# A change to a kernel

A Trainium2 kernel in raw Bass. Each change is traced through the code before it is run; then its result is given, and at the end why.

## The inputs

The reference program's inputs, by name, type and shape:

~~~text
x: float32 [2, 512, 144]
cond_1152: float32 [2, 144]
L0_cond_W_qkv: float32 [144, 432]
L0_cond_b_qkv: float32 [432]
L0_cond_W_proj: float32 [144, 144]
L0_cond_b_proj: float32 [144]
L0_cond_W_fc1: float32 [144, 576]
L0_cond_b_fc1: float32 [576]
L0_cond_W_fc2: float32 [576, 144]
L0_cond_b_fc2: float32 [144]
L0_cond_W_ada: float32 [144, 864]
L0_cond_b_ada: float32 [864]
L1_cond_qkv_w: float32 [144, 432]
L1_cond_qkv_b: float32 [432]
L1_cond_proj_w: float32 [144, 144]
L1_cond_proj_b: float32 [144]
L1_cond_fc1_w: float32 [144, 576]
L1_cond_fc1_b: float32 [576]
L1_cond_fc2_w: float32 [576, 144]
L1_cond_fc2_b: float32 [144]
L1_cond_ada_w: float32 [144, 864]
L1_cond_ada_b: float32 [864]
L2_cond_P: float32 [144, 64]
L2_cond_W: float32 [2016, 144]
L2_cond_b: float32 [2016]
L3_cond_w_adaln: float32 [144, 864]
L3_cond_b_adaln: float32 [864]
L3_cond_w_qkv: float32 [144, 432]
L3_cond_b_qkv: float32 [432]
L3_cond_w_proj: float32 [144, 144]
L3_cond_b_proj: float32 [144]
L3_cond_w_gate: float32 [144, 4]
L3_cond_w1: float32 [4, 144, 576]
L3_cond_b1: float32 [4, 576]
L3_cond_w2: float32 [4, 576, 144]
L3_cond_b2: float32 [4, 144]
~~~

## The kernel

This version passes the check below. Parts that the changes do not touch are left out, as marked.

~~~python
from contextlib import ExitStack
import concourse.bass as bass
from concourse import mybir
from concourse.alu_op_type import AluOpType as ALU
F32 = mybir.dt.float32
F32R = mybir.dt.float32r
ACT = mybir.ActivationFunctionType
AX = mybir.AxisListType
RED = bass.bass_isa.ReduceOp
B, L, C = 2, 512, 144
T = B * L // 128
H, D = 16, 9
FF = 4 * C
E = 4
NL = 3
TAIL = C - 128
ROT = 64
GR = 4
NG = H // GR
EPS = 1e-6
MC = [(0, 128), (128, 128), (256, 128), (384, 128), (512, 64)]
QC, KC, VC, PC, W1C = 0, 512, 1024, 1184, 1328
COLS = [W1C + FF, W1C + FF, W1C + E * FF + E]
GC = W1C + E * FF
NSQ = 16
TAYLOR = 12
EXPM_BANK = 5
MASKS_ON_ACT = 3
SCORES_AFTER = 6
UNITS = 4 * B * NG
def unit_of(v):
    return divmod(v, 4) if 0 <= v < UNITS else None
ROW_PERIOD, ROW_AT, DOTS_AT, UPDATE_AT = 6, 2, 3, 5
ROWS_IN_ATTENTION = (8 * 16 - UPDATE_AT - 1) // ROW_PERIOD + 1
ROWS_IN_MLP = 6
HEADS_ROW = ROT - 2 * T - ROWS_IN_MLP
HEADS_END = HEADS_ROW + 2 * T
FIRST_ROWS = HEADS_ROW - ROWS_IN_ATTENTION - ROWS_IN_MLP
def row_steps(n, m, at=ROW_AT):
    step, off = divmod(m - at, ROW_PERIOD)
    return [FIRST_ROWS + step] if n == 0 and off == 0 and 0 <= step < ROWS_IN_ATTENTION else []
def mlp_step(n, b, m):
    first = [HEADS_ROW - ROWS_IN_MLP, HEADS_END, None][n]
    place = {(0, 2): 0, (0, 4): 1, (1, 2): 2, (1, 4): 3, (2, 0): 4, (2, 1): 5}.get((b, m))
    return [] if first is None or place is None else [first + place]
def expm_steps(j):
    each = -(-(TAYLOR + NSQ) // (T + 1))
    return range(each * j, min(each * (j + 1), TAYLOR + NSQ))
def build(nc, t, out):
    with ExitStack() as ctx:
        def sb(name, shape, dt=F32):
            return ctx.enter_context(nc.sbuf_tensor(name, shape, dt))
        def sem(name):
            return ctx.enter_context(nc.semaphore(name))
        psum = ctx.enter_context(nc.psum_tensor("psum", [128, 8, 512], F32))
# ... lines 56 to 70 left out
        Pb = ws[:, 4096:8192].rearrange("p (n s q) -> p n s q", n=4, s=2)
        mt = sb("mt", [128, 2, 512])
        nmx = sb("nmx", [128, 2, 16])
        mhi = sb("mhi", [128, 2, 16], F32R)
        oT = sb("oT", [128, 2, 512])
        tBf = oT[:].rearrange("p s q -> p (s q)")
        rden = sb("rden", [128, 16])
        G = sb("G", [128, B, 5, 512])
        Gf = G[:].rearrange("p b m q -> p (b m q)")
        adaA = [Gf[:, 2368 * s:2368 * s + 1184] for s in range(2)]
        adaB = [Gf[0:17, 2368 * s + 1184:2368 * s + 2368] for s in range(2)]
        skA, skB = ws[:, 0:4096], ws[0:17, 4096:8192]
        hq = Gf[:, 0:T * 3 * C].rearrange("p (t c) -> p t c", t=T)
        prod = [ws[:, k * H * H * D:(k + 1) * H * H * D] for k in range(3)]
        hden = ws[:, 6912:6912 + T * H].rearrange("p (t h) -> p t h", t=T)
        hmax = ws[:, 7040:7040 + 2 * H].rearrange("p (t h) -> p t h", t=2)
        tmp = sb("tmp", [128, 4, 2 * C])
        acc = tmp[:].rearrange("p n c -> p (n c)").rearrange("p (t c) -> p t c", c=C)
        WA = sb("WA", [128, COLS[2]])
        WB = sb("WB", [96, COLS[2]], F32R)
        W2 = sb("W2", [128, E, 5, C])
        WAs = [WA, sb("WA1", [128, COLS[1]]), WA]
        WBs = [WB, sb("WB1", [96, COLS[1]], F32R), WB]
        W2s = [W2, sb("W21", [128, 1, 5, C]), W2]
        spare = W2[:, 1:E].rearrange("p e m c -> p (e m c)")
        raws = [spare, spare, ws[:, 4096:8192]]
        cA = sb("cA", [128, 4, B])
        cB = sb("cB", [17, 4, B])
        srepA = sb("srepA", [128, B, 128])
        srepB = sb("srepB", [17, B, 128])
        mod = sb("mod", [128, NL, 4, 2, B])
        gates = sb("gates", [128, NL, B, 2 * C])
        stats = sb("stats", [128, T, 6])
        mv = sb("mv", [128, T, 2])
        rstd = sb("rstd", [128, T])
        vare = sb("vare", [128, T])
        power = sb("power", [128, T + 1])
        sgn = sb("sgn", [ROT, ROT])
        thr = sb("thr", [128, NSQ])
        eye2 = sb("eye2", [128, 2 * ROT])
        skew = sb("skew", [128, ROT])
        skp = sb("skp", [128, 2, ROT])
        n1 = sb("n1", [128, 2])
        sq = sb("sq", [128, 3, NSQ])
        Rm = sb("Rm", [128, 2, ROT])
        Rk = sb("Rk", [128, 2, ROT])
        QA = sb("QA", [128, 2, C])
        vrow = sb("vrow", [128, C])
        vsq = sb("vsq", [128, C])
        qs = sb("qs", [128, 8])
        junk = sb("junk", [128, 2, C])
        tiny = sb("tiny", [128, 1])
        dots = sb("dots", [128, 2])
        ucol = sb("ucol", [128, 2])
        UTx = sb("UTx", [128, 224])
        RU = sb("RU", [128, C])
        MA = sb("MA", [128, B, C])
        MB = sb("MB", [96, B, C], F32R)
        hS = tBf.rearrange("p (n h k) -> p n h k", n=4, h=H)
        hO = tmp[:].rearrange("p n c -> p (n c)").rearrange("p (t c) -> p t c", c=C)
        Rm_flat = Rm[:].rearrange("p s n -> p (s n)")
        Rk_flat = Rk[:].rearrange("p s n -> p (s n)")
        MBf = tmp[0:96, 0, :].rearrange("p (b c) -> p b c", b=B)
        lg = sb("lg", [128, T, E])
        m1 = sb("m1", [128, T])
        ahead, tied = (mt[:, k, 0:T * E * E].rearrange("p (t e f) -> p t e f", t=T, e=E) for k in range(2))
        cnt = sb("cnt", [128, 2, T, E])
        cw = sb("cw", [128, T, E])
        den = sb("den", [128, T])
        filled = [sem(f"bank{k}_filled") for k in range(8)]
        drained = [sem(f"bank{k}_drained") for k in range(8)]
        const_in = sem("const_in")
        ada_in = [sem(f"ada{n}_in") for n in range(NL)]
        wa_in = [sem(f"weights{n}_in") for n in range(NL)]
        raw_in = [sem(f"tail_weights{n}_in") for n in range(NL)]
        wb_high = sem("wb_high")
        skew_in = sem("skew_in")
        x_in = sem("x_in")
        sgn_in = sem("sgn_in")
        basis_in = sem("basis_in")
        preset = sem("preset")
        silu_exp = sem("silu_exp")
        silu_done = sem("silu_done")
        wb_done = sem("wb_done")
        xe_nat = sem("xe_nat")
        xe_dup = sem("xe_dup")
        tB_done = sem("tB_done")
        hi_done = sem("hi_done")
        km_act = sem("km_act")
        km_pool = sem("km_pool")
        mt_done = sem("mt_done")
        x_done = sem("x_done")
        x_final = sem("x_final")
        norm_max = sem("norm_max")
        rm_init = sem("rm_init")
        rm_less_one = sem("rm_less_one")
        rowsum = sem("rowsum")
        vrow_ready = sem("vrow_ready")
        dots_done = sem("dots_done")
        reflector_done = sem("reflector_done")
        basis_updated = sem("basis_updated")
        var_done = sem("var_done")
        rstd_done = sem("rstd_done")
        kept_done = sem("kept_done")
        ut_done = sem("ut_done")
        m_done = sem("m_done")
        lg_exp = sem("lg_exp")
        hprod_done = sem("hprod_done")
        hsum_done = sem("hsum_done")
        hs_done = sem("hs_done")
        hp_done = sem("hp_done")
        ho_done = sem("ho_done")
        head_norm = sem("head_norm")
        lg_ready = sem("lg_ready")
        stored = sem("stored")
        dve_step = sem("dve_step")
        pool_step = sem("pool_step")
        ada_h = [t[f"ada{n}"] for n in range(NL)]
        block = ctx.enter_context(nc.Block())
        use = {}
        uses = [0] * 8
        def full(eng, job):
            k, n = use[job]
            eng.wait_ge(filled[k], n)
            return psum[:, k, :]
        def empty(job):
            return drained[use[job][0]]
        def evacuated(eng, job):
            k, n = use[job]
            eng.wait_ge(drained[k], n)
        def by_quarters(ap, s):
            return ap.rearrange("p (v u a) -> p a u v", v=4, u=4) if s == 3 else ap
        def in_order(ap, s):
            return ap.rearrange("p (a u v) -> p a u v", u=4, v=4) if s == 3 else ap
        @block.tensor
        def _(pe):
            def claim(job, k):
                if uses[k]:
                    pe.wait_ge(drained[k], uses[k])
                uses[k] += 1
                use[job] = (k, uses[k])
                return psum[:, k, :]
            def tail_mm(o, lhsT, rhs, stop=True):
                return pe.matmul(o, lhsT, rhs, start=False, stop=stop)
            def ada_vectors(n, part):
                if part == 0:
                    pe.wait_ge(ada_in[n], 32)
                    claim(("ada", n), 6)
                o = psum[:, 6, :]
                for kind in (2 * part, 2 * part + 1):
                    for ab, (c0, m) in enumerate(((0, 128), (128, 96))):
                        at = (kind * 2 + ab) * B
                        c = kind * 224 + c0
                        pe.matmul(o[0:m, at:at + B], adaA[n % 2][:, c:c + m], cA[:, 3, :], start=True, stop=False)
                        last = tail_mm(o[0:m, at:at + B], adaB[n % 2][:, c:c + m], cB[:, 3, :])
                if part == 1:
                    last.then_inc(filled[6], 1)
            def gate_vectors(n):
                for b in range(B):
                    k = 6 - 2 * b
                    o = claim(("gate", n, b), k)
                    pe.matmul(o[:, 0:2 * C], srepA[:, b, :], adaA[n % 2][:, 896:1184], start=True, stop=False)
                    tail_mm(o[:, 0:2 * C], srepB[:, b, :], adaB[n % 2][:, 896:1184]).then_inc(filled[k], 1)
            def generators(part):
                if part == 0:
                    pe.wait_ge(skew_in, 32)
                    claim("skew", 5)
                o = psum[:, 5, :]
                for j in range(ROT // 8 * part, ROT // 8 * (part + 1)):
                    pe.matmul(o[0:ROT, 2 * j:2 * j + 2], skA[:, j * ROT:(j + 1) * ROT], cA[:, 3, :], start=True, stop=False)
                    last = tail_mm(o[0:ROT, 2 * j:2 * j + 2], skB[:, j * ROT:(j + 1) * ROT], cB[:, 3, :])
                if part == 7:
                    last.then_inc(filled[5], 1)
            def exponential(k):
                if k == 0:
                    pe.wait_ge(rm_init, 1)
                o = claim(("expm", k), EXPM_BANK)
                if k:
                    evacuated(pe, ("expm", k - 1))
                for b in range(B):
                    rows = slice(64 * b, 64 * b + 64)
                    for s in range(2):
                        left = skp[rows, s, :] if k < TAYLOR else Rm[rows, 1 - s, :]
                        last = pe.matmul(o[rows, s * ROT:(s + 1) * ROT], left, Rm[rows, s, :], start=True, stop=True)
                last.then_inc(filled[EXPM_BANK], 1)
            def reflect_row(i):
                if i:
                    pe.wait_ge(basis_updated, i)
                o = claim(("house", i), 7)
                pe.matmul(o[:, 0:C - i], ident[0:ROT, i:i + 1].broadcast_to([ROT, 128]), QA[0:ROT, 0, i:C],
                          start=True, stop=True).then_inc(filled[7], 1)
            def subspace_map():
                pe.wait_ge(basis_updated, ROT)
                o = claim("UT", 6)
                pe.transpose(o[0:ROT, 0:64], QA[64:128, 0, 0:ROT], ident[64:128, 64:128])
                pe.transpose(o[0:ROT, 64:C], QA[0:80, 1, 0:ROT], ident[0:80, 0:80]).then_inc(filled[6], 1)
                pe.wait_ge(ut_done, 1)
                pe.wait_ge(rm_less_one, 1)
                o = claim("RU", 6)
                for b in range(B):
                    rows = slice(64 * b, 64 * b + 64)
                    last = pe.matmul(o[rows, 0:C], Rm[rows, 1, :], UTx[rows, 0:C], start=True, stop=True)
                last.then_inc(filled[6], 1)
                evacuated(pe, "RU")
                for b in range(B):
                    o = claim(("MA", b), 6)
                    rows = slice(64 * b, 64 * b + 64)
                    pe.matmul(o[:, 0:C], UTx[rows, 0:128], RU[rows, :], start=True, stop=True)
                    pe.matmul(o[0:96, C:2 * C], UTx[rows, 128:224], RU[rows, :], start=True, stop=True).then_inc(filled[6], 1)
            pe.wait_ge(const_in, 16 * 7)
            pe.wait_ge(silu_done, 1)
            def to_features(s):
                for half in range(2):
                    pe.wait_ge(xe_dup, 2 * (2 * s + half + 1))
                    o = claim(("tA", s, half), 2 * half)
                    for j in range(4):
                        last = pe.transpose(o[:, j * 128:(j + 1) * 128], xe[:, 4 * half + j, 0:128], ident[:])
                    last.then_inc(filled[2 * half], 1)
                    o = claim(("tB", s, half), 2 * half + 1)
                    for j in range(4):
                        last = pe.transpose(o[0:96, j * 128:(j + 1) * 128], xe[:, 4 * half + j, 128:224], ident[:])
                    last.then_inc(filled[2 * half + 1], 1)
            for i in range(FIRST_ROWS):
                if i == 0:
                    pe.wait_ge(basis_in, 16)
                    pe.wait_ge(const_in, 16 * 7)
                reflect_row(i)
                if i == 0:
                    pe.wait_ge(silu_done, 1)
                if i < 2:
                    ada_vectors(0, i)
                if i == 2:
                    gate_vectors(0)
                if i == 3:
                    to_features(0)
                if 3 <= i < 11:
                    generators(i - 3)
                for n in (1, 2):
                    if i == 9 + 2 * n:
                        ada_vectors(n, 0)
                        ada_vectors(n, 1)
                    if i == 10 + 2 * n:
                        gate_vectors(n)
            def ready(s, half):
                evacuated(pe, ("tA", s, half))
                pe.wait_ge(tB_done, 2 * s + half + 1)
            def token_major(name, s, wa, wb, width, banks):
                for pair in range(T // 2):
                    if pair % 2 == 0:
                        ready(s, pair // 2)
                    k = banks[pair % len(banks)]
                    o = claim((*name, pair), k)
                    for j in range(2):
                        tok = slice((2 * pair + j) * 128, (2 * pair + j + 1) * 128)
                        pe.matmul(o[:, j * width:(j + 1) * width], tA[:, tok], wa(pair // 2), start=True, stop=False)
                        last = tail_mm(o[:, j * width:(j + 1) * width], tB[:, tok], wb(pair // 2))
                    last.then_inc(filled[k], 1)
            def st_mm(n, i, kb, half):
                if kb == 0 and half == 0:
                    evacuated(pe, ("mt", n, i))
                claim(("st", n, i, kb, half), 2 * half)
                for s in range(2):
                    last = pe.matmul(psum[:, 2 * half + s, :], km[:, i % 3, 2 * s + half, kb * 128:(kb + 1) * 128],
                                     q2[:, i % 2, :], start=True, stop=True)
                last.then_inc(filled[2 * half], 1)
            def pv_mm(n, i, kb):
                if kb == 0:
                    claim(("pv", n, i), 6)
                unit = ((n // 2 * 8 + i) * 4 + kb) * 2
                for pr in range(2):
                    evacuated(pe, ("st", n, i, kb, pr))
                for c in range(GR):
                    pr, s = c % 2, c // 2
                    last = pe.matmul(psum[32 * c:32 * c + 32, 6, :], Vh[:, (i // NG) * 4 + kb, (i % NG) * GR + c, :],
                                     Pb[:, (unit + pr) % 4, s, :], start=(kb == 0), stop=(kb == 3))
                if kb == 3:
                    last.then_inc(filled[6], 1)
            def mx_mm(n, i, qt, j):
                for c in ((0, 2, 1, 3)[j],):
                    k = 4 + j % 2
                    o = claim(("mx", n, i, qt, c), k)
                    pe.matmul(o, q1[:, i % 2, qt * 128:(qt + 1) * 128], km[:, i % 3, c, :],
                              start=True, stop=True).then_inc(filled[k], 1)
                    for step in row_steps(n, (i * 4 + qt) * 4 + j):
                        reflect_row(step)
            def mt_mm(n, i):
                pe.wait_ge(mt_done, 2 * (n // 2 * 8 + i + 1))
                o = claim(("mt", n, i), 7)
                for qt in range(4):
                    last = pe.transpose(o[:, qt * 128:(qt + 1) * 128], mt[:, i % 2, qt * 128:(qt + 1) * 128], ident[:])
                last.then_inc(filled[7], 1)
            def ot_mm(n, i):
                evacuated(pe, ("pv", n, i))
                o = claim(("ot", n, i), 7)
                for qt in range(4):
                    last = pe.transpose(o[:, qt * 128:(qt + 1) * 128], oT[:, i % 2, qt * 128:(qt + 1) * 128], ident[:])
                last.then_inc(filled[7], 1)
            def hidden(n, e, b, s):
                ready(s, b)
                for m, (c0, w) in enumerate(MC):
                    k = m % 4
                    o = claim(("f1", n, e, b, m), k)
                    c = W1C + e * FF + c0
                    pe.matmul(o[0:w, :], WAs[n][:, c:c + w], tA[:, b * L:(b + 1) * L], start=True, stop=False)
                    tail_mm(o[0:w, :], WBs[n][:, c:c + w], tB[:, b * L:(b + 1) * L]).then_inc(filled[k], 1)
                    for step in mlp_step(n, b, m):
                        reflect_row(step)
# ... lines 378 to 392 left out
            def qk_mm(n, s, i, part):
                b, g = divmod(i, NG)
                o = claim(("qk", n, i, part), 7)
                c = (QC, KC)[part] + g * 128
                pe.matmul(o, WAs[n][:, c:c + 128], tA[:, b * L:(b + 1) * L], start=True, stop=False)
                tail_mm(o, WBs[n][:, c:c + 128], tB[:, b * L:(b + 1) * L]).then_inc(filled[7], 1)
# ... lines 399 to 482 left out
        def _(sp):
            sp.dma_start(QA[:], t["aug"]).then_inc(basis_in, 16)
            for name, dst in (("ident", ident[:]), ("neg_lo", neg_lo[:]), ("silu_fix", silu_fix[:]), ("tri", tri[:]),
                              ("condA", cA[:, 0, :]), ("condB", cB[:, 0, :]), ("thr", thr[:])):
                sp.dma_start(dst, t[name]).then_inc(const_in, 16)
            def vectors(n):
                sp.dma_start(adaA[n % 2], ada_h[n][0:128, :]).then_inc(ada_in[n], 16)
                sp.dma_start(adaB[n % 2], ada_h[n][128:145, :]).then_inc(ada_in[n], 16)
            def weights(n):
                sp.dma_start(WAs[n][:, 0:COLS[n]], t[f"wa{n}"]).then_inc(wa_in[n], 16)
                ne = E if n == NL - 1 else 1
                if n == NL - 1:
                    sp.wait_ge(wb_done, 2)
                sp.dma_start(W2s[n][:, 0:ne, :, :], t[f"w2{n}"]).then_inc(wa_in[n], 16)
            def tail_weights(n):
                sp.dma_start(raws[n][0:96, 0:COLS[n]], t[f"wb{n}"]).then_inc(raw_in[n], 16)
# ... lines 499 to 502 left out
            for name, dst in (("sgn", sgn[:]), ("eye2", eye2[:])):
                sp.dma_start(dst, t[name]).then_inc(sgn_in, 16)
            tail_weights(0)
            weights(0)
            vectors(1)
            for b in range(B):
                evacuated(sp, ("gate", 0, b))
            vectors(2)
            sp.wait_ge(wb_done, 1)
            tail_weights(1)
            weights(1)
            sp.wait_ge(x_done, 8)
            weights(2)
            sp.wait_ge(head_norm, B)
            tail_weights(2)
            for pair in range(T // 2):
                sp.wait_ge(x_final, pair + 1)
                sp.dma_start(out.rearrange("(t p) c -> p t c", p=128)[:, 2 * pair:2 * pair + 2, :],
                             x[:, 2 * pair:2 * pair + 2, :]).then_inc(stored, 16)
            sp.wait_ge(stored, 16 * (T // 2))
        @block.vector
        def _(dve):
            steps = [0]
            def then(ins):
                steps[0] += 1
                ins.then_inc(dve_step, 1)
                dve.wait_ge(dve_step, steps[0])
            dve.memset(mt[:], 0.0).then_inc(preset, 1)
            dve.memset(xe[:], 0.0).then_inc(preset, 1)
            dve.wait_ge(preset, 2)
            for k in range(3):
                at = 128 + 32 * k + TAIL
                dve.memset(xe[:, :, at:at + 1], 1.0).then_inc(preset, 1)
            dve.memset(UTx[:], 0.0).then_inc(preset, 1)
            dve.memset(tiny[:], 1e-15)
            dve.memset(power[:, 0:T], -0.5).then_inc(preset, 1)
            dve.memset(power[:, T:T + 1], 0.5).then_inc(preset, 1)
            dve.wait_ge(preset, 8)
            dve.wait_ge(silu_exp, 2)
            dve.tensor_scalar(cA[:, 2, :], cA[:, 1, :], 1.0, None, ALU.add)
            then(dve.tensor_scalar(cB[:, 2, :], cB[:, 1, :], 1.0, None, ALU.add))
            dve.reciprocal(cA[:, 2, :], cA[:, 2, :])
            then(dve.reciprocal(cB[:, 2, :], cB[:, 2, :]))
            dve.tensor_tensor(cA[:, 3, :], cA[:, 0, :], cA[:, 2, :], ALU.mult)
            then(dve.tensor_tensor(cB[:, 2, :], cB[:, 0, :], cB[:, 2, :], ALU.mult))
            then(dve.tensor_scalar(cB[:, 3, :], cB[:, 2, :], silu_fix[:, 0:1], silu_fix[:, 1:2], ALU.mult, ALU.add))
            dve.tensor_copy(srepA[:], cA[:, 3, :].unsqueeze(2).broadcast_to([128, B, 128]))
            dve.tensor_copy(srepB[:], cB[:, 3, :].unsqueeze(2).broadcast_to([17, B, 128])).then_inc(silu_done, 1)
            def ada_vectors(n):
                v = full(dve, ("ada", n))[:, 0:16].rearrange("p (k a b) -> p k a b", k=4, a=2)
                for kind in range(4):
                    dve.tensor_scalar(mod[:, n, kind, 0, :], v[:, kind, 0, :], float(kind % 2), None, ALU.add)
                    ins = dve.tensor_scalar(mod[0:96, n, kind, 1, :], v[0:96, kind, 1, :], float(kind % 2), None, ALU.add)
                ins.then_inc(empty(("ada", n)), 1)
            def gate_vectors(n):
                for b in range(B):
                    o = full(dve, ("gate", n, b))
                    dve.tensor_copy(gates[:, n, b, :], o[:, 0:2 * C]).then_inc(empty(("gate", n, b)), 1)
            def generators():
                dve.wait_ge(sgn_in, 32)
                o = full(dve, "skew")
                for b in range(B):
                    ins = dve.tensor_tensor(skew[64 * b:64 * b + 64, :], o[0:ROT, b:2 * ROT:2], sgn[:], ALU.mult)
                ins.then_inc(empty("skew"), 1)
                evacuated(dve, "skew")
                dve.tensor_reduce(n1[:, 0:1], skew[:], AX.X, ALU.add, apply_absolute_value=True).then_inc(rowsum, 1)
            def exponential_start():
                dve.wait_ge(norm_max, 1)
                then(dve.tensor_tensor(sq[:, 0], n1[:, 1:2].broadcast_to([128, NSQ]), thr[:], ALU.is_gt))
                dve.tensor_scalar(sq[:, 1], sq[:, 0], -1.0, 1.0, ALU.mult, ALU.add)
                then(dve.tensor_scalar(sq[:, 2], sq[:, 0], -0.5, 1.0, ALU.mult, ALU.add))
                w = NSQ
                while w > 1:
                    w //= 2
                    then(dve.tensor_tensor(sq[:, 2, 0:w], sq[:, 2, 0:w], sq[:, 2, w:2 * w], ALU.mult))
                then(dve.tensor_scalar(skp[:, 1, :], skew[:], sq[:, 2, 0:1], None, ALU.mult))
                dve.tensor_scalar(skp[:, 0, :], skp[:, 1, :], -1.0, None, ALU.mult)
                dve.tensor_copy(Rm_flat, eye2[:]).then_inc(rm_init, 1)
            def exponential(k):
                job = ("expm", k)
                o = full(dve, job)[:, 0:2 * ROT]
                if k < TAYLOR:
                    dve.scalar_tensor_tensor(Rm_flat, o, 1.0 / (TAYLOR - k), eye2[:], ALU.mult, ALU.add).then_inc(empty(job), 1)
                else:
                    dve.wait_ge(kept_done, k - TAYLOR + 1)
                    dve.scalar_tensor_tensor(Rm_flat, o, sq[:, 0, k - TAYLOR:k - TAYLOR + 1], Rk_flat,
                                             ALU.mult, ALU.add).then_inc(empty(job), 1)
            def exponential_end():
                evacuated(dve, ("expm", TAYLOR + NSQ - 1))
                dve.tensor_tensor(Rm_flat, Rm_flat, eye2[:], ALU.subtract).then_inc(rm_less_one, 1)
            def reflect_dots(i):
                dve.wait_ge(vrow_ready, i + 1)
                if i:
                    dve.wait_ge(basis_updated, i)
                for c in range(2):
                    ins = dve.tensor_tensor_reduce(out=junk[:, c, i:C], in0=QA[:, c, i:C], in1=vrow[:, i:C], scale=1.0,
                                                   scalar=0.0, op0=ALU.mult, op1=ALU.add, accum_out=dots[:, c:c + 1])
                ins.then_inc(dots_done, 1)
            def reflect_update(i):
                dve.wait_ge(reflector_done, i + 1)
                beta, den = qs[:, 3:4], qs[:, 4:5]
                alpha = vrow[:, i:i + 1]
                then(dve.tensor_scalar(den, alpha, beta, qs[:, 0:1], ALU.mult, ALU.subtract))
                dve.tensor_scalar(alpha, alpha, beta, None, ALU.subtract)
                dve.reciprocal(den, den)
                then(dve.scalar_tensor_tensor(ucol[:], QA[:, :, i], beta, dots[:], ALU.mult, ALU.subtract))
                then(dve.tensor_scalar(ucol[:], ucol[:], den, -1.0, ALU.mult, ALU.mult))
                for c in range(2):
                    ins = dve.scalar_tensor_tensor(QA[:, c, i:C], vrow[:, i:C], ucol[:, c:c + 1], QA[:, c, i:C], ALU.mult, ALU.add)
                ins.then_inc(basis_updated, 1)
            def subspace_map():
                o = full(dve, "UT")
                dve.tensor_copy(UTx[0:64, 0:C], o[0:ROT, 0:C])
                dve.tensor_copy(UTx[64:128, 0:C], o[0:ROT, 0:C]).then_inc(empty("UT"), 1)
                evacuated(dve, "UT")
                for k in range(1, 3):
                    ins = dve.tensor_copy(UTx[:, 128 + 32 * k:128 + 32 * k + TAIL], UTx[:, 128:C])
                ins.then_inc(ut_done, 1)
                o = full(dve, "RU")
                dve.tensor_copy(RU[:], o[:, 0:C]).then_inc(empty("RU"), 1)
                for b in range(B):
                    job = ("MA", b)
                    o = full(dve, job)
                    dve.tensor_copy(MA[:, b, :], o[:, 0:C])
                    dve.tensor_copy(MB[:, b, :], o[0:96, C:2 * C])
                    dve.tensor_copy(MBf[:, b, :], o[0:96, C:2 * C]).then_inc(empty(job), 1)
                    evacuated(dve, job)
                    dve.tensor_tensor(MB[64:96, b, :], MBf[64:96, b, :], MB[64:96, b, :].bitcast(F32), ALU.subtract).then_inc(m_done, 1)
            norms = [0]
            added = [0]
            def statistics(half):
                if added[0]:
                    dve.wait_ge(x_done, added[0])
                tiles = range(4 * half, 4 * half + 4)
                for tt in tiles:
                    ins = dve.bn_stats(stats[:, tt, :], x[:, tt, :])
                then(ins)
                for tt in tiles:
                    ins = dve.bn_aggr(mv[:, tt, :], stats[:, tt, :])
                then(ins)
                span = slice(4 * half, 4 * half + 4)
                dve.tensor_scalar(vare[:, span], mv[:, span, 1], EPS, None, ALU.add).then_inc(var_done, 1)
            def normalise(half):
                norms[0] += 1
                dve.wait_ge(rstd_done, norms[0])
                for tt in range(4 * half, 4 * half + 4):
                    dve.tensor_scalar(xe[:, tt, 0:C], x[:, tt, :], mv[:, tt, 0:1], rstd[:, tt:tt + 1],
                                      ALU.subtract, ALU.mult).then_inc(xe_nat, 1)
            def mains(s, n, kind):
                for half in range(2):
                    job = ("tA", s, half)
                    o = full(dve, job)
                    dst, o = by_quarters(tA[:, half * L:(half + 1) * L], s), in_order(o, s)
                    if kind is None:
                        ins = dve.tensor_copy(dst, o)
                    else:
                        ins = dve.tensor_scalar(dst, o, mod[:, n, kind + 1, 0, half:half + 1],
                                                mod[:, n, kind, 0, half:half + 1], ALU.mult, ALU.add)
                    ins.then_inc(empty(job), 1)
                    evacuated(dve, ("tB", s, half))
                    cols = slice(half * L, (half + 1) * L)
                    dve.tensor_tensor(tB[32:64, cols], tBf[32:64, cols], tB[32:64, cols].bitcast(F32),
                                      ALU.subtract).then_inc(tB_done, 1)
            def low_tail_weights(n):
                dve.wait_ge(raw_in[n], 16)
                dve.wait_ge(wb_high, n + 1)
                dve.tensor_tensor(WBs[n][64:96, 0:COLS[n]], raws[n][64:96, 0:COLS[n]],
                                  WBs[n][64:96, 0:COLS[n]].bitcast(F32), ALU.subtract).then_inc(wb_done, 1)
            for i in range(FIRST_ROWS):
                if i == 0:
                    dve.wait_ge(basis_in, 16)
                reflect_dots(i)
                if i == 2:
                    ada_vectors(0)
                    dve.wait_ge(x_in, 16)
                    statistics(0)
                    statistics(1)
                    normalise(0)
                    normalise(1)
                if i == 3:
                    gate_vectors(0)
                if i == 4:
                    mains(0, 0, 0)
                if i == 6:
                    low_tail_weights(0)
                if i == 11:
                    generators()
                for n in (1, 2):
                    if i == 10 + 2 * n:
                        ada_vectors(n)
                        gate_vectors(n)
                if i == 13:
                    dve.memset(ws[:, 0:4096], 0.0).then_inc(preset, 1)
                reflect_update(i)
            dve.memset(G[64:65, :, 4, :], 1.0).then_inc(preset, 1)
            def residual(name, n, which, half):
                for pair in (2 * half, 2 * half + 1):
                    job = (*name, pair)
                    o = full(dve, job)
                    gt = gates[:, n, half, which * C:(which + 1) * C].unsqueeze(1).broadcast_to([128, 2, C])
                    dve.tensor_tensor(tmp[:, pair, :].rearrange("p (j c) -> p j c", j=2),
                                      o[:, 0:2 * C].rearrange("p (j c) -> p j c", j=2), gt, ALU.mult).then_inc(empty(job), 1)
                    evacuated(dve, job)
                    xs = x[:, 2 * pair:2 * pair + 2, :].rearrange("p t c -> p (t c)")
                    dve.tensor_tensor(xs, xs, tmp[:, pair, :], ALU.add).then_inc(x_done, 1)
                    added[0] += 1
                    if which == 1:
                        for step in mlp_step(n, 2, pair):
                            reflect_dots(step)
                            reflect_update(step)
            def normalised(n, i):
                b, g = divmod(i, NG)
                job = ("ot", n, i)
                o = full(dve, job)
                then(dve.reciprocal(rden[:], o[:, D::32]))
                heads = o.rearrange("p (q c d) -> p q c d", q=4, c=GR)
                dst = xe[:, 4 * b:4 * b + 4, g * GR * D:(g + 1) * GR * D].rearrange("p q (c d) -> p q c d", c=GR)
                rd = rden[:].rearrange("p (q c) -> p q c", q=4)
                for qt in range(4):
                    ins = dve.tensor_tensor(dst[:, qt], heads[:, qt, :, 0:D], rd[:, qt].unsqueeze(2).broadcast_to([128, GR, D]), ALU.mult)
                ins.then_inc(empty(job), 1)
            def split(n, i, part):
                job = ("qk", n, i, part)
                o = full(dve, job)
                unit = n // 2 * 8 + i
                dve.wait_ge(hi_done, 2 * unit + 2 - part)
                if part == 1 and unit:
                    dve.wait_ge(km_act, MASKS_ON_ACT * unit)
                    dve.wait_ge(km_pool, (GR - MASKS_ON_ACT) * unit)
                dve.scalar_tensor_tensor(k_tmp[:] if part else q1[:, i % 2, :], hi_tmp[:, part, :].bitcast(F32),
                                         neg_lo[:, part:part + 1], o, ALU.mult, ALU.add).then_inc(empty(job), 1)
            def attention(n):
                split(n, 0, 1)
                split(n, 0, 0)
                for u in range(UNITS + SCORES_AFTER + 2):
# ... lines 738 to 753 left out
                    if part == 0 and 0 <= g - 1 < B * NG:
                        job = ("mt", n, g - 1)
                        o = full(dve, job)
                        dve.tensor_tensor(q2[:, (g - 1) % 2, :], q1[:, (g - 1) % 2, :].bitcast(F32), o, ALU.add).then_inc(empty(job), 1)
                normalised(n, B * NG - 1)
                dve.wait_ge(empty(("ot", n, B * NG - 1)), use[("ot", n, B * NG - 1)][1])
            def heads():
                exponential_start()
                def exponentials(j, part):
                    for k in expm_steps(j)[part:part + 1]:
                        exponential(k)
                for j in range(T + 1):
                    first, second = HEADS_ROW + 2 * j, HEADS_ROW + 2 * j + 1
                    if j < T:
                        reflect_dots(first)
                        S = hS[:, j % 4]
                        dve.wait_ge(hprod_done, 2 * (j + 1))
                        if j >= 4:
                            dve.wait_ge(ho_done, j - 3)
                        dve.tensor_reduce(S, prod[j % 2].rearrange("p (h k d) -> p h k d", h=H, k=H), AX.X, ALU.add).then_inc(hsum_done, 1)
                    exponentials(j, 0)
                    if j < T:
                        reflect_update(first)
                        dve.wait_ge(hsum_done, j + 1)
                        then(dve.tensor_reduce(hmax[:, j % 2], S, AX.X, ALU.max))
                        dve.tensor_tensor(S, S, hmax[:, j % 2].unsqueeze(2).broadcast_to([128, H, H]), ALU.subtract).then_inc(hs_done, 1)
                    t1 = j - 1
                    S1 = hS[:, t1 % 4]
                    if j >= 1:
                        dve.wait_ge(hp_done, t1 + 1)
                        dve.tensor_reduce(hden[:, t1], S1, AX.X, ALU.add)
                    if j < T:
                        reflect_dots(second)
                    if j >= 1:
                        pv = prod[2].rearrange("p (h d k) -> p h d k", h=H, d=D)
                        vv = hq[:, t1, 2 * C:3 * C].rearrange("p (k d) -> p d k", k=H)
                        if t1:
                            dve.wait_ge(ho_done, t1)
                        then(dve.tensor_tensor(pv, S1.unsqueeze(2).broadcast_to([128, H, D, H]),
                                               vv.unsqueeze(1).broadcast_to([128, H, D, H]), ALU.mult))
                    exponentials(j, 1)
                    if j < T:
                        reflect_update(second)
                    if j >= 1:
                        dve.reciprocal(hden[:, t1], hden[:, t1])
                        dve.tensor_reduce(hO[:, t1, :].rearrange("p (h d) -> p h d", h=H), pv, AX.X, ALU.add).then_inc(ho_done, 1)
                    exponentials(j, 2)
                    for k in expm_steps(j)[3:]:
# ... lines 802 to 817 left out
            for n in range(NL):
# ... lines 819 to 828 left out
                else:
                    attention(n)
                mains(s + 1, n, None)
                for half in range(B):
                    residual(("proj", n), n, 0, half)
# ... lines 834 to 849 left out
                else:
                    o = full(dve, "logits")
                    dve.tensor_copy(lg[:].rearrange("p t e -> p (t e)"), o[:, 0:T * E]).then_inc(empty("logits"), 1)
                    evacuated(dve, "logits")
                    then(dve.tensor_reduce(m1[:], lg[:], AX.X, ALU.max))
                    other = lg[:].unsqueeze(2).broadcast_to([128, T, E, E])
                    own = lg[:].unsqueeze(3).broadcast_to([128, T, E, E])
                    dve.tensor_tensor(ahead, other, own, ALU.is_gt)
                    then(dve.tensor_tensor(tied, other, own, ALU.is_equal))
                    then(dve.tensor_tensor(tied, tied, tri[:].unsqueeze(1).broadcast_to([128, T, E, E]), ALU.mult))
                    then(dve.tensor_tensor(ahead, ahead, tied, ALU.add))
                    then(dve.tensor_reduce(cnt[:, 0], ahead, AX.X, ALU.add))
                    then(dve.tensor_scalar(cnt[:, 0], cnt[:, 0], 1.5, None, ALU.is_lt))
                    dve.tensor_tensor(cw[:], lg[:], m1[:].unsqueeze(2).broadcast_to([128, T, E]), ALU.subtract).then_inc(lg_ready, 1)
                    dve.wait_ge(lg_exp, 1)
                    then(dve.tensor_tensor(cw[:], cnt[:, 1], cnt[:, 0], ALU.mult))
                    then(dve.tensor_reduce(den[:], cw[:], AX.X, ALU.add))
                    then(dve.reciprocal(den[:], den[:]))
                    then(dve.tensor_tensor(cw[:], cw[:], den[:].unsqueeze(2).broadcast_to([128, T, E]), ALU.mult))
                    for e in range(E):
                        for pair in range(T // 2):
                            job = ("f2", n, e, pair)
                            o = full(dve, job)
                            for j in range(2):
                                tt = 2 * pair + j
                                if e == 0:
                                    ins = dve.tensor_scalar(acc[:, tt, :], o[:, j * C:(j + 1) * C], cw[:, tt, e:e + 1], None, ALU.mult)
                                else:
                                    ins = dve.scalar_tensor_tensor(acc[:, tt, :], o[:, j * C:(j + 1) * C], cw[:, tt, e:e + 1],
                                                                   acc[:, tt, :], ALU.mult, ALU.add)
                            ins.then_inc(empty(job), 1)
                            evacuated(dve, job)
                            if e == E - 1:
                                gt = gates[:, n, pair // 2, C:2 * C].unsqueeze(1).broadcast_to([128, 2, C])
                                xs, ac = x[:, 2 * pair:2 * pair + 2, :], acc[:, 2 * pair:2 * pair + 2, :]
                                then(dve.tensor_tensor(ac, ac, gt, ALU.mult))
                                dve.tensor_tensor(xs, xs, ac, ALU.add).then_inc(x_final, 1)
                if n == 1:
                    for tt in range(T):
                        dve.tensor_copy(xe[:, tt, 0:C], x[:, tt, :]).then_inc(xe_nat, 1)
                    mains(6, n, None)
                    subspace_map()
                    for pair in range(T // 2):
                        job = ("rot", pair)
                        o = full(dve, job)
                        xs = x[:, 2 * pair:2 * pair + 2, :].rearrange("p t c -> p (t c)")
                        ins = dve.tensor_tensor(xs, xs, o[:, 0:2 * C], ALU.add).then_inc(empty(job), 1)
                    evacuated(dve, job)
        @block.scalar
        def _(act):
# ... lines 900 to 902 left out
            def reflect_row(i):
                job = ("house", i)
                o = full(act, job)
                if i:
                    act.wait_ge(basis_updated, i)
                act.activation(vrow[:, i:C], o[:, 0:C - i], ACT.Copy).then_inc(vrow_ready, 1)
                act.activation(vsq[:, i:C], o[:, 0:C - i], ACT.Square, bias=tiny[:], accum_out=qs[:, 0:1]).then_inc(empty(job), 1)
            def tails(s, n, kind):
                for half in range(2):
                    job = ("tB", s, half)
                    o = full(act, job)
                    for dst, rows in ((tB, slice(0, 96)), (tBf, slice(32, 64))):
                        d, r = by_quarters(dst[rows, half * L:(half + 1) * L], s), in_order(o[rows, :], s)
                        if kind is None:
                            ins = act.activation(d, r, ACT.Copy)
                        else:
                            ins = act.activation(d, r, ACT.Identity, scale=mod[rows, n, kind + 1, 1, half:half + 1],
                                                 bias=mod[rows, n, kind, 1, half:half + 1])
                    ins.then_inc(empty(job), 1)
            def out_copy(n, i):
                job = ("pv", n, i)
                act.activation(oT[:, i % 2, :], full(act, job), ACT.Copy).then_inc(empty(job), 1)
            def high(n, i, part):
                job = ("qk", n, i, part)
                o = full(act, job)
                if i:
                    evacuated(act, ("qk", n, i - 1, part))
                act.activation(hi_tmp[:, part, :], o, ACT.Copy).then_inc(hi_done, 1)
            def masks(n, i):
                evacuated(act, ("qk", n, i, 1))
                for c in range(MASKS_ON_ACT):
                    act.activation(km[:, i % 3, c, :], k_tmp[:], ACT.Copy, scale=neg_lo[:, 2 + c:3 + c]).then_inc(km_act, 1)
# ... lines 935 to 966 left out
                def kept(k):
                    if k >= TAYLOR:
                        evacuated(act, ("expm", k - 1))
                        act.activation(Rk_flat, Rm_flat, ACT.Copy, scale=sq[:, 1, k - TAYLOR:k - TAYLOR + 1]).then_inc(kept_done, 1)
# ... lines 971 to 984 left out
            def high_tail_weights(n):
                act.wait_ge(raw_in[n], 16)
                act.activation(WBs[n][:, 0:COLS[n]], raws[n][0:96, 0:COLS[n]], ACT.Copy).then_inc(wb_high, 1)
# ... lines 988 to 996 left out
            for n in range(NL):
# ... lines 998 to 1003 left out
                else:
                    attention(n)
                tails(s + 1, n, None)
                tails(s + 2, n, 2)
                if n == NL - 1:
# ... lines 1009 to 1024 left out
                if n == 1:
                    tails(6, n, None)
        @block.gpsimd
        def _(pool):
            raised = {}
            def signal(ins, s):
                raised[s.name] = raised.get(s.name, 0) + 1
                ins.then_inc(s, 1)
                pool.wait_ge(s, raised[s.name])
            halves = [0]
            def tail_copies(half, job=None):
                if job == "heads":
                    pool.wait_ge(head_norm, half + 1)
                elif job:
                    evacuated(pool, job)
                else:
                    halves[0] += 1
                    pool.wait_ge(xe_nat, 4 * halves[0])
                rows = xe[:, 4 * half:4 * half + 4, :]
                for k in range(1, 3):
                    at = 128 + 32 * k
                    signal(pool.tensor_copy(rows[:, :, at:at + TAIL], rows[:, :, 128:C]), xe_dup)
            def max_rows(n, i):
                for c in (1, 3):
                    evacuated(pool, ("mx", n, i, 3, c))
                m = nmx[:, i % 2, :]
                signal(pool.tensor_copy(mhi[:, i % 2, :], m), pool_step)
                signal(pool.tensor_copy(mt[:, i % 2, 27::32], mhi[:, i % 2, :].bitcast(F32)), mt_done)
                signal(pool.tensor_tensor(mt[:, i % 2, 28::32], m, mhi[:, i % 2, :].bitcast(F32), ALU.subtract), mt_done)
            norms = [0]
            def rstds():
                for half in range(B):
                    norms[0] += 1
                    pool.wait_ge(var_done, norms[0])
                    span = slice(4 * half, 4 * half + 4)
                    signal(pool.tensor_tensor(rstd[:, span], vare[:, span], power[:, span], ALU.pow), rstd_done)
                for half in range(B):
                    tail_copies(half)
            def masks(n, i):
                evacuated(pool, ("qk", n, i, 1))
                if i >= 3:
                    for pr in range(2):
                        evacuated(pool, ("st", n, i - 3, 3, pr))
                for c in range(MASKS_ON_ACT, GR):
                    signal(pool.tensor_scalar(km[:, i % 3, c, :], k_tmp[:], neg_lo[:, 2 + c:3 + c], None, ALU.mult), km_pool)
            def attention(n):
                masks(n, 0)
# ... lines 1072 to 1084 left out
                def products(j, half):
                    if half == 0:
                        evacuated(pool, ("hqkv", j))
                        if j >= 2:
                            pool.wait_ge(hsum_done, j - 1)
                    hh = slice(half * H // 2, (half + 1) * H // 2)
                    q, k = (hq[:, j, p * C:(p + 1) * C].rearrange("p (h d) -> p h d", h=H) for p in range(2))
                    pj = prod[j % 2].rearrange("p (h k d) -> p h k d", h=H, k=H)[:, hh]
                    signal(pool.tensor_tensor(pj, q[:, hh].unsqueeze(2).broadcast_to([128, H // 2, H, D]),
                                              k.unsqueeze(1).broadcast_to([128, H // 2, H, D]), ALU.mult), hprod_done)
# ... lines 1095 to 1106 left out
            def reflector(i):
                sigma, root, sign2, beta = (qs[:, c:c + 1] for c in range(4))
                alpha = vrow[:, i:i + 1]
                pool.wait_ge(vrow_ready, i + 1)
                if i:
                    pool.wait_ge(basis_updated, i)
                signal(pool.tensor_scalar(sign2, alpha, 0.0, -2.0, ALU.is_ge, ALU.mult), pool_step)
                evacuated(pool, ("house", i))
                signal(pool.tensor_tensor(root, sigma, power[:, T:T + 1], ALU.pow), pool_step)
                signal(pool.tensor_scalar(beta, sign2, 1.0, root, ALU.add, ALU.mult), reflector_done)
            for i in range(FIRST_ROWS):
                reflector(i)
# ... lines 1119 to 1142 left out
def constants():
# ... lines 1144 to 1157 left out
    eye2 = np.tile(np.eye(ROT, dtype=np.float32), (2, 2))
# ... lines 1159 to 1167 left out
    def with_bias(w, b):
        return np.concatenate([w, b.reshape(1, -1)], 0)
    def cols_tail3(w):
        o = np.zeros((w.shape[0], 224), np.float32)
        o[:, :128] = w[:, :128]
        for k in range(3):
            o[:, 128 + 32 * k:144 + 32 * k] = w[:, 128:]
        return o
    def rows_tail3(w):
        o = np.zeros((96, w.shape[1]), np.float32)
        for k in range(3):
            o[32 * k:32 * k + 17] = w[128:145]
        return o
    def qkv(w):
        q, k, vv = (w[:, j * C:(j + 1) * C].reshape(-1, H, D) for j in range(3))
        oq = np.zeros((w.shape[0], H, 32), np.float32)
        ok = np.zeros((w.shape[0], H, 32), np.float32)
        for j in range(3):
            oq[:, :, j * D:(j + 1) * D] = q
            ok[:, :, j * D:(j + 1) * D] = k
        ok[C, :, 27:29] = 1
        ov = np.zeros((w.shape[0], H, D + 1), np.float32)
        ov[:, :, :D] = vv
        ov[C, :, D] = 1
        return [o.reshape(w.shape[0], -1) for o in (oq, ok, ov)]
    def fc2(ws, bs):
        o = np.zeros((128, len(ws), 5, C), np.float32)
        for e, (w, b) in enumerate(zip(ws, bs)):
            for m, (c0, n) in enumerate(MC):
                o[:n, e, m] = w[c0:c0 + n]
            o[64, e, 4] = b
        return o
# ... lines 1200 to 1233 left out
def kernel(**inputs):
    import concourse.bacc as bacc
    from concourse.bass_utils import run_bass_kernel_spmd
    arrays = lay_out(inputs)
    nc = bacc.Bacc("TRN2", target_bir_lowering=False, num_devices=1)
    t = {k: nc.dram_tensor(f"in_{k}", z.shape, F32, kind="ExternalInput").ap() for k, z in arrays.items()}
    out = nc.dram_tensor("x_out", (B * L, C), F32, kind="ExternalOutput").ap()
    build(nc, t, out)
    r = run_bass_kernel_spmd(nc, [{f"in_{k}": z for k, z in arrays.items()}], core_ids=[0])
    return r.results[0]["x_out"].reshape(B, L, C)
~~~

## The check

Each version is built for the chip and then run in the instruction-level simulator with its race detector on. The run must end, and the outputs must be finite and agree with the reference within bounds. A version can fail by a data race, a semaphore race, a deadlock, NaN or inf, wrong values, a read of memory that it has not written, or a refusal by the build. The simulator fills memory that was never written with NaN and refuses most reads of bytes that still belong to an earlier tile.

## Change 1, to the kernel above

~~~diff
--- before.py
+++ after.py
@@ -168,6 +168,7 @@
         vrow_ready = sem("vrow_ready")
         dots_done = sem("dots_done")
         reflector_done = sem("reflector_done")
+        row_updated = sem("row_updated")
         basis_updated = sem("basis_updated")
         var_done = sem("var_done")
         rstd_done = sem("rstd_done")
@@ -255,7 +256,7 @@
                 last.then_inc(filled[EXPM_BANK], 1)
             def reflect_row(i):
                 if i:
-                    pe.wait_ge(basis_updated, i)
+                    pe.wait_ge(row_updated, i)
                 o = claim(("house", i), 7)
                 pe.matmul(o[:, 0:C - i], ident[0:ROT, i:i + 1].broadcast_to([ROT, 128]), QA[0:ROT, 0, i:C],
                           start=True, stop=True).then_inc(filled[7], 1)
@@ -602,14 +603,14 @@
                 dve.wait_ge(reflector_done, i + 1)
                 beta, den = qs[:, 3:4], qs[:, 4:5]
                 alpha = vrow[:, i:i + 1]
-                then(dve.tensor_scalar(den, alpha, beta, qs[:, 0:1], ALU.mult, ALU.subtract))
-                dve.tensor_scalar(alpha, alpha, beta, None, ALU.subtract)
+                dve.tensor_scalar(den, alpha, beta, qs[:, 0:1], ALU.mult, ALU.subtract)
+                then(dve.scalar_tensor_tensor(ucol[:], QA[:, :, i], beta, dots[:], ALU.mult, ALU.subtract))
                 dve.reciprocal(den, den)
-                then(dve.scalar_tensor_tensor(ucol[:], QA[:, :, i], beta, dots[:], ALU.mult, ALU.subtract))
+                then(dve.tensor_scalar(alpha, alpha, beta, None, ALU.subtract))
                 then(dve.tensor_scalar(ucol[:], ucol[:], den, -1.0, ALU.mult, ALU.mult))
-                for c in range(2):
-                    ins = dve.scalar_tensor_tensor(QA[:, c, i:C], vrow[:, i:C], ucol[:, c:c + 1], QA[:, c, i:C], ALU.mult, ALU.add)
-                ins.then_inc(basis_updated, 1)
+                for c, done in ((0, row_updated), (1, basis_updated)):
+                    dve.scalar_tensor_tensor(QA[:, c, i:C], vrow[:, i:C], ucol[:, c:c + 1], QA[:, c, i:C],
+                                             ALU.mult, ALU.add).then_inc(done, 1)
             def subspace_map():
                 o = full(dve, "UT")
                 dve.tensor_copy(UTx[0:64, 0:C], o[0:ROT, 0:C])
~~~

### Trace

1. The diff, in order.
 - A new semaphore `row_updated`.
 - PE `reflect_row(i)` waits `row_updated >= i` where it waited `basis_updated >= i`; it reads `QA[0:ROT, 0, i:C]` and fills bank 7.
 - DVE `reflect_update(i)`: the `den` instruction loses its `then`. The first `ucol` instruction moves up behind it and carries a `then`. The `alpha` subtraction moves behind the reciprocal with a `then`. Buffers: `qs[:, 0:1]`, `qs[:, 3:5]`, `vrow`, `ucol`, `QA`, `dots`.
 - The two `QA` updates now increment separately: c=0 `row_updated`, c=1 `basis_updated`.

2. Counts of the new semaphore. Each `reflect_update` raises `row_updated` by 1 and `basis_updated` by 1, where before only the latter rose. For i=0 PE waits for nothing. For i=1 it needs `row_updated >= 1`, given by update 0. For i=63 it needs 63, given by updates 0 to 62. Each count is raised only by DVE and update i comes after row i's reflector, so increments cannot run ahead of a wait. No cycle arises: update i never waits on row i+1. This closes.

3. Does PE's earlier start meet the c=1 update? PE for row i reads only `QA[0:ROT, 0, i:C]`; the instruction still running writes `QA[:, 1, i-1:C]`. The bytes are disjoint. The c=0 write has completed when its own increment fires. The bank-7 claim still waits `drained[7]`, and ACT's read of bank 7 waits `filled[7]`.

4. Does ACT overwrite `vrow` under the c=1 update, which reads `vrow[:, i:C]`? ACT `reflect_row` keeps `act.wait_ge(basis_updated, i)` before writing `vrow`, and `basis_updated` fires on the c=1 instruction, the last reader. The c=0 instruction precedes it on the DVE queue, which the Trainium skill describes as strict FIFO. Pool's `reflector` also keeps its `basis_updated` wait before rewriting `qs`. Nothing is lost here.

5. Does the next overwrite of `QA[:, 0]` meet PE's read? DVE update i waits `reflector_done >= i+1`. Pool raises that after `evacuated(pool, ("house", i))`, ACT raises the drain after reading bank 7, and ACT waited on the matmul's fill. The chain closes at `evacuated(pool, ("house", i))`.

6. Scalars inside the new `reflect_update`, for i=0. Order on DVE:
 - wait `reflector_done >= 1`
 - `den = alpha*beta - sigma`, no increment
 - `ucol = QA[:, :, 0]*beta - dots`, `then`
 - `den = 1/den`
 - `alpha -= beta`, `then`
 - `ucol = ucol*den*-1`, `then`
 - the two `QA` updates.
 
 The reciprocal reads `den` after the `then` of the instruction that follows the `den` write, so in FIFO order that write is complete. The `alpha` subtraction writes what the `den` instruction read, behind the same wait. The scaling of `ucol` reads `den` behind the `then` of the `alpha` instruction, which follows the reciprocal. The `QA` updates read `vrow` and `ucol` behind two waits. All of these close.

7. The remaining input of the first `ucol` instruction is `dots`. Who orders its bytes? They are written in `reflect_dots(i)` by two instructions with `accum_out=dots[:, c:c + 1]`, the second with `ins.then_inc(dots_done, 1)`. No printed line waits on `dots_done`.
 
 Before the change, `then(dve.tensor_scalar(den, ...))` stood between: DVE waited for `den`, which follows `reflect_dots` on the queue, so both `dots` columns were complete before `ucol` read them. That wait has gone. The new first `then` sits on the reading instruction itself, and waits only after that instruction has issued.

8. Could `reflector_done` stand in for it? Pool's `reflector(0)` waits `vrow_ready >= 1` and the drain of ("house", 0). Both come from ACT's `reflect_row(0)`, which waits only on PE's fill for i=0. PE's `reflect_row(0)` needs `basis_in`, `const_in` and `silu_done`. None of these depends on `reflect_dots(0)`, which itself waits on `vrow_ready`. So `reflector_done` can reach 1 while the dots are in flight.

9. Do instructions between the two calls cover it? In the first loop at i=0, `reflect_dots(0)` is followed directly by `reflect_update(0)`: the conditions name i = 2, 3, 4, 6, 11, 12, 14 and 13. At i=2, `statistics` carries `then` waits that cover it by chance. At i=1 and 5 nothing stands between. In `residual`, `reflect_dots(step)` and `reflect_update(step)` are adjacent as well. The hidden part of `heads` cannot alter row 0.

10. Does one queue order the read after the write by itself? The Trainium skill's VectorE page says the DRAIN does not make a same-engine read-after-write safe: without a semaphore, a following instruction can read a fresh [P,1] statistic stale. It adds that one intervening DVE instruction removed the stale value, and here `den` does intervene on silicon. That is a timing observation; no semaphore orders the pair. The kernel itself waits on its own `dve_step` or job semaphore before every dependent DVE read examined, for instance `evacuated(dve, "skew")` before the reduction of `skew`. A detector that works from semaphores therefore sees two unordered accesses to `dots`: the write of `reflect_dots(0)` and the read of the `ucol` instruction.

11. Remaining places. `subspace_map` on PE waits `basis_updated >= ROT`; the c=0 update of the last row precedes c=1 in FIFO order, so both halves are in place. `reflect_dots(i)` waits `basis_updated >= i` before reading `QA` and before rewriting `dots`, which the previous update read. Algebra: the first `ucol` does not use `alpha` or `den`, `den` still uses `alpha` before subtraction, and the `QA` update still uses it after, so the values in program order are unchanged. The operand forms are those of the earlier lines, so no build refusal is suggested. One more semaphore is about 70 named ones out of the 256 on the core, of which some are reserved.

12. Ranking. The counts, PE's earlier start and the arithmetic hold. The removed `then` on `den` was the only wait between the writes of `dots` and their read, and the gap is met at row 0 on every schedule, in the first rows the kernel executes. The forecast is a data race on `dots` within the DVE queue, ahead of any numerical comparison.

Verdict before the run: it fails with a data race (chance of passing: 6 in 100).

### Result

The version failed with a data race.

~~~text
RaceCondition: Single-core race (core 0)
READ(dots) without proper synchronization with prior op WRITE(dots) which is DVE instruction #19, but this READ is only synchronized with DVE instructions through #18.
Prior Instruction I-3306 : DVE TENSOR_TENSOR_REDUCE wait:S[vrow_ready]>=1 out=[dt.float32@junk_set:[[288, 128], [1, 144]], dt.float32@dots_set:[[2, 128], [1, 1]]] in=[dt.float32@QA_set:[[288, 128], [1, 144]], dt.float32@vrow_set:[[144, 128], [1, 144]], 0, 1] isa_opcode=174 verify=True op_name=TENSOR_TENSOR_REDUCE rd1_en=True subdim=0 shape=CustomDveShape.TTSS imm2=0.0 row=1 perf_max=0 stateful=False 
Current Instruction I-3310 : DVE TensorScalarPtr out=[dt.float32@ucol_set:[[2, 128], [1, 2]]] in=[dt.float32@QA_set:[[288, 128], [144, 2]], dt.float32@qs_set+3:[[8, 128], [1, 1]], dt.float32@dots_set:[[2, 128], [1, 2]]] op0=AluOpType.mult reverse0=False op1=AluOpType.subtract reverse1=False apply_transpose=False is_tensor_scalar_addr=False is_scalar_tensor_tensor=True is_tensor_tensor_scan=False negate_second_output=False  update:S[dve_step]++1
~~~

## Trying a fix

Step 7 found it: I-3306, DVE instruction #19, writes the first `dots` column, and I-3310, the first `ucol` instruction, reads `dots` while synchronized only through #18. The read needs a completion wait before it; `dots_done >= i + 1` supplies that without restoring the `then` on `den`.

~~~diff
--- before.py
+++ after.py
@@ -605,4 +605,5 @@
                 alpha = vrow[:, i:i + 1]
                 dve.tensor_scalar(den, alpha, beta, qs[:, 0:1], ALU.mult, ALU.subtract)
+                dve.wait_ge(dots_done, i + 1)
                 then(dve.scalar_tensor_tensor(ucol[:], QA[:, :, i], beta, dots[:], ALU.mult, ALU.subtract))
                 dve.reciprocal(den, den)
~~~

Each `reflect_dots(i)` raises `dots_done` once, on its second instruction, so count i + 1 covers both columns. The next increment follows the wait on DVE, so neither a semaphore race nor a deadlock should arise while rows keep their order. The attention calls are left out, and they could break that order. The `den`, `vrow` and `ucol` accesses remain covered by the two following waits, so a hidden second fault seems unlikely. Chance of passing: 93 in 100.

The patched version passed the check.

The run confirms that waiting for `dots_done` before the first `ucol` instruction closes the race at each call of `reflect_update`; the patched version was not run on a chip. It cures the fault and gives up no line of the change.

The forecast's "the two following waits" miscounts: three `then` waits follow, and the last covers the scaled `ucol`. Its remark on row order in the attention calls concerns left-out lines.

## Why change 1 failed

The deciding rule comes from the message: on DVE, queue order alone does not order a same-engine read after a write. The read needs a completion wait in front of it, and a `then` on the reading instruction comes too late. In the passing kernel `then(dve.tensor_scalar(den, ...))` stood before the `ucol` read.

The Trainium skill's VectorE page agrees, measuring stale reads, but one intervening DVE instruction removed them, and `den` intervenes here. Harm on a chip is therefore unclear.

The trace in hindsight. Step 7 decided it, and step 8 correctly ruled out `reflector_done`. Step 9 did the same for other instructions at row 0, the row of the message.

Step 12 is false in "was the only wait between the writes of `dots` and their read": `dve.wait_ge(reflector_done, i + 1)` also stands there, and step 8 shows why it does not order the writes of `dots` before their read. At i=2 the `then` waits of `statistics` stand there as well, as step 9 says.

The first result bears out step 10: the checker does not accept queue order with `den` in between. The patched version still has the moved first `ucol` instruction, the moved `alpha` subtraction and the split `QA` updates, and it passed, so the closures of steps 3 to 6 fit the simulator result. No deciding step rested on left-out lines.

To carry over. When a same-engine wait is moved or dropped, list every earlier write that the wait also covered, such as an accumulator output of a preceding function, and check that a wait that covers each write still stands before its first read.
